# Second projection of the final feed-forward layer: two token tiles per PSUM bank, banks alternating by chunk, and paired residual adds and output stores

A Trainium2 kernel in raw Bass, reviewed for correctness before it was run.

## The reference

~~~python
import numpy as np
import jax
import jax.numpy as jnp
def _softmax(x, axis=-1):
    return jax.nn.softmax(x, axis=axis)
def _gelu(x):
    return jax.nn.gelu(x, approximate=True)
def _silu(x):
    return jax.nn.silu(x)
def _sigmoid(x):
    return jax.nn.sigmoid(x)
def _layernorm(x, axis=-1, eps=1e-05):
    m = jnp.mean(x, axis=axis, keepdims=True)
    v = jnp.var(x, axis=axis, keepdims=True)
    return (x - m) / jnp.sqrt(v + eps)
def _scatter_add(tgt, idx, src, axis=0):
    return tgt.at[idx].add(src)
def _segment_sum(src, seg, n):
    return jax.ops.segment_sum(src, seg, n)
kernel_name = 'mk_flamingo_gated_d2_seqx_r8_c0b0f7'
def setup_inputs(seed: int=0):
    np.random.seed(seed)
    _w = jnp.asarray
    def _rec_inputs():
        import jax
        import jax.numpy as jnp
        _rk = jax.random.key(seed)
        x = 7.22e-05 + 1 * jax.random.normal(jax.random.fold_in(_rk, 1), (64, 64, 256), jnp.float32)
        _lenS = 64 - jax.random.randint(jax.random.fold_in(_rk, 7), (64,), 0, max(1, 64 // 4) + 1, jnp.int32)
        _lenS2 = 64 - jax.random.randint(jax.random.fold_in(_rk, 8), (64,), 0, max(1, 64 // 4) + 1, jnp.int32)
        _ctx_512P = jax.random.normal(jax.random.fold_in(_rk, 11), (64, 16, 64), jnp.float32)
        _ctx_512c = jax.random.dirichlet(jax.random.fold_in(_rk, 511), 0.3 * jnp.ones((16,), jnp.float32), (64, 64))
        _ctx_512t = jnp.einsum('bsk,bkd->bsd', _ctx_512c, _ctx_512P)
        _ctx_512t = _ctx_512t * jax.lax.rsqrt(jnp.mean(jnp.square(_ctx_512t)) + 1e-12) * 0.953939
        ctx_512 = -0.000514642 + 1.00011 * (_ctx_512t + 0.3 * jax.random.normal(jax.random.fold_in(_rk, 611), (64, 64, 64), jnp.float32))
        _g = jax.random.normal(jax.random.fold_in(_rk, 9001), (2, 2), jnp.float32)
        _g = jnp.sign(_g) * jnp.maximum(jnp.abs(_g), 1.0) + (_g == 0) * 1.0
        g_xattn = _g[0]
        g_ffn = _g[1]
        return (x, ctx_512, g_xattn, g_ffn)
    x, ctx_512, g_xattn, g_ffn = _rec_inputs()
    def _L0_xattn_setup():
        import jax, jax.numpy as jnp
        import numpy as np
        B, S, E = (2, 256, 256)
        QH, KVH = (32, 8)
        D = E // QH
        G = QH // KVH
        DROPOUT = 1.0
        key = jax.random.key(seed)
        k1, k2, k3 = jax.random.split(key, 3)
        q = jax.random.normal(k1, (B, S, E), dtype=jnp.float32)
        k = jax.random.normal(k2, (B, S, E // G), dtype=jnp.float32)
        v = jax.random.normal(k3, (B, S, E // G), dtype=jnp.float32)
        return {'q': q, 'k': k, 'v': v}
    _L0_xattn_all = _L0_xattn_setup()
    _L0_xattn_in = {k: v for k, v in _L0_xattn_all.items() if k in ()}
    del _L0_xattn_all
    def _L0_ffn_setup():
        import jax, jax.numpy as jnp
        import numpy as np
        H = 256
        E = 64
        I = 64
        SI = 64
        TOP_K = 8
        B, T = (2, 64)
        key = jax.random.key(seed)
        ks = jax.random.split(key, 8)
        s = 0.02
        return {'h': jax.random.normal(ks[0], (B, T, H), jnp.float32), 'gate_w': jax.random.normal(ks[1], (E, H), jnp.float32) * s, 'gu_w': jax.random.normal(ks[2], (E, 2 * I, H), jnp.float32) * s, 'dp_w': jax.random.normal(ks[3], (E, H, I), jnp.float32) * s, 'sh_gate_w': jax.random.normal(ks[4], (SI, H), jnp.float32) * s, 'sh_up_w': jax.random.normal(ks[5], (SI, H), jnp.float32) * s, 'sh_down_w': jax.random.normal(ks[6], (H, SI), jnp.float32) * s, 'sh_gate1_w': jax.random.normal(ks[7], (1, H), jnp.float32) * s}
    _L0_ffn_all = _L0_ffn_setup()
    _L0_ffn_in = {k: v for k, v in _L0_ffn_all.items() if k in ('gate_w', 'gu_w', 'dp_w', 'sh_gate_w', 'sh_up_w', 'sh_down_w', 'sh_gate1_w')}
    del _L0_ffn_all
    def _L1_xattn_setup():
        import jax, jax.numpy as jnp
        import numpy as np
        import math
        D_MODEL = 256
        N_HEADS = 16
        N_GROUPS = 4
        HEADS_PER_GROUP = N_HEADS // N_GROUPS
        HEAD_DIM = D_MODEL // N_HEADS
        B, S = (2, 256)
        key = jax.random.key(seed)
        k1, k2, k3, k4, k5 = jax.random.split(key, 5)
        q = jax.random.normal(k1, (B, S, D_MODEL), dtype=jnp.float32)
        k = jax.random.normal(k2, (B, S, N_GROUPS * HEAD_DIM), dtype=jnp.float32)
        v = jax.random.normal(k3, (B, S, N_GROUPS * HEAD_DIM), dtype=jnp.float32)
        lim = 1.0 / math.sqrt(D_MODEL)
        Wc = jax.random.uniform(k4, (D_MODEL, D_MODEL), minval=-lim, maxval=lim, dtype=jnp.float32)
        bc = jax.random.uniform(k5, (D_MODEL,), minval=-lim, maxval=lim, dtype=jnp.float32)
        return {'q': q, 'k': k, 'v': v, 'Wc': Wc, 'bc': bc}
    _L1_xattn_all = _L1_xattn_setup()
    _L1_xattn_in = {k: v for k, v in _L1_xattn_all.items() if k in ('Wc', 'bc')}
    del _L1_xattn_all
    def _L1_ffn_setup():
        import jax, jax.numpy as jnp
        import numpy as np
        FP8_MAX = 448.0
        def _fp8_matmul(x2d, w):
            scale_x = jnp.maximum(jnp.max(jnp.abs(x2d)) / FP8_MAX, 1e-06)
            scale_w = jnp.maximum(jnp.max(jnp.abs(w)) / FP8_MAX, 1e-06)
            x8 = (x2d / scale_x).astype(jnp.float8_e4m3fn)
            w8 = (w / scale_w).astype(jnp.float8_e4m3fn)
            out = jnp.matmul(x8.astype(x2d.dtype), w8.astype(x2d.dtype).T)
            return out * (scale_x * scale_w)
        key = jax.random.key(seed)
        k1, k2, k3 = jax.random.split(key, 3)
        dim = 256
        B, S = (4, 256)
        x = jax.random.normal(k1, (B, S, dim), dtype=jnp.float32)
        std = 0.5 * dim ** (-0.5)
        w_fc = jax.random.normal(k2, (4 * dim, dim), dtype=jnp.float32) * std
        w_proj = jax.random.normal(k3, (dim, 4 * dim), dtype=jnp.float32) * std
        return {'x': x, 'w_fc': w_fc, 'w_proj': w_proj}
    _L1_ffn_all = _L1_ffn_setup()
    _L1_ffn_in = {k: v for k, v in _L1_ffn_all.items() if k in ('w_fc', 'w_proj')}
    del _L1_ffn_all
    return {'x': x, 'ctx_512': ctx_512, 'g_xattn': g_xattn, 'g_ffn': g_ffn, 'L0_ffn_gate_w': _L0_ffn_in['gate_w'], 'L0_ffn_gu_w': _L0_ffn_in['gu_w'], 'L0_ffn_dp_w': _L0_ffn_in['dp_w'], 'L0_ffn_sh_gate_w': _L0_ffn_in['sh_gate_w'], 'L0_ffn_sh_up_w': _L0_ffn_in['sh_up_w'], 'L0_ffn_sh_down_w': _L0_ffn_in['sh_down_w'], 'L0_ffn_sh_gate1_w': _L0_ffn_in['sh_gate1_w'], 'L1_xattn_Wc': _L1_xattn_in['Wc'], 'L1_xattn_bc': _L1_xattn_in['bc'], 'L1_ffn_w_fc': _L1_ffn_in['w_fc'], 'L1_ffn_w_proj': _L1_ffn_in['w_proj']}
def reference(x, ctx_512, g_xattn, g_ffn, L0_ffn_gate_w, L0_ffn_gu_w, L0_ffn_dp_w, L0_ffn_sh_gate_w, L0_ffn_sh_up_w, L0_ffn_sh_down_w, L0_ffn_sh_gate1_w, L1_xattn_Wc, L1_xattn_bc, L1_ffn_w_fc, L1_ffn_w_proj):
    import jax
    import jax.numpy as jnp
    def _L0_xattn_ref(q, k, v):
        import jax, jax.numpy as jnp
        import numpy as np
        B, S, E = (2, 256, 256)
        QH, KVH = (32, 8)
        D = E // QH
        G = QH // KVH
        DROPOUT = 1.0
        b, s, _ = q.shape
        qh = q.reshape(b, s, KVH, G, D).transpose(0, 2, 3, 1, 4)
        kh = k.reshape(b, s, KVH, D).transpose(0, 2, 1, 3)
        vh = v.reshape(b, s, KVH, D).transpose(0, 2, 1, 3)
        scale = 1.0 / jnp.sqrt(jnp.float32(D))
        scores = jnp.einsum('bkgsd,bktd->bkgst', qh, kh) * scale
        attn = jax.nn.softmax(scores, axis=-1) / DROPOUT
        out = jnp.einsum('bkgst,bktd->bkgsd', attn, vh)
        return out.transpose(0, 3, 1, 2, 4).reshape(b, s, E)
    def _L0_ffn_ref(h, gate_w, gu_w, dp_w, sh_gate_w, sh_up_w, sh_down_w, sh_gate1_w):
        import jax, jax.numpy as jnp
        import numpy as np
        H = 256
        E = 64
        I = 64
        SI = 64
        TOP_K = 8
        B, T = (2, 64)
        Bb, Tt, Hh = h.shape
        x = h.reshape(Bb * Tt, Hh)
        N = x.shape[0]
        logits = x @ gate_w.T
        topv, topi = jax.lax.top_k(logits, TOP_K)
        rw = jax.nn.softmax(topv.astype(jnp.float32), axis=-1).astype(x.dtype)
        W = jnp.zeros((N, E), x.dtype).at[jnp.arange(N)[:, None], topi].set(rw)
        gu = jnp.einsum('nh,eih->nei', x, gu_w)
        gate, up = (gu[..., :I], gu[..., I:])
        inter = jax.nn.silu(gate) * up
        inter_w = inter * W[:, :, None]
        out = jnp.einsum('nei,ehi->nh', inter_w, dp_w)
        sh_inter = jax.nn.silu(x @ sh_gate_w.T) * (x @ sh_up_w.T)
        sh_out = sh_inter @ sh_down_w.T
        sh_g = jax.nn.sigmoid(x @ sh_gate1_w.T)
        out = out + sh_g * sh_out
        return out.reshape(Bb, Tt, Hh)
    def _L1_xattn_ref(q, k, v, Wc, bc):
        import jax, jax.numpy as jnp
        import numpy as np
        import math
        D_MODEL = 256
        N_HEADS = 16
        N_GROUPS = 4
        HEADS_PER_GROUP = N_HEADS // N_GROUPS
        HEAD_DIM = D_MODEL // N_HEADS
        B, S = (2, 256)
        b, s, _ = q.shape
        qh = q.reshape(b, s, N_GROUPS, HEADS_PER_GROUP, HEAD_DIM).transpose(0, 2, 3, 1, 4)
        kh = k.reshape(b, s, N_GROUPS, HEAD_DIM).transpose(0, 2, 1, 3)
        vh = v.reshape(b, s, N_GROUPS, HEAD_DIM).transpose(0, 2, 1, 3)
        scale = 1.0 / math.sqrt(HEAD_DIM)
        scores = jnp.einsum('bghsd,bgtd->bghst', qh, kh) * scale
        probs = jax.nn.softmax(scores, axis=-1)
        out = jnp.einsum('bghst,bgtd->bghsd', probs, vh)
        out = out.transpose(0, 3, 1, 2, 4).reshape(b, s, D_MODEL)
        return out @ Wc.T + bc
    def _L1_ffn_ref(x, w_fc, w_proj):
        import jax, jax.numpy as jnp
        import numpy as np
        FP8_MAX = 448.0
        def _fp8_matmul(x2d, w):
            scale_x = jnp.maximum(jnp.max(jnp.abs(x2d)) / FP8_MAX, 1e-06)
            scale_w = jnp.maximum(jnp.max(jnp.abs(w)) / FP8_MAX, 1e-06)
            x8 = (x2d / scale_x).astype(jnp.float8_e4m3fn)
            w8 = (w / scale_w).astype(jnp.float8_e4m3fn)
            out = jnp.matmul(x8.astype(x2d.dtype), w8.astype(x2d.dtype).T)
            return out * (scale_x * scale_w)
        shape = x.shape
        x2d = x.reshape(-1, shape[-1])
        h = _fp8_matmul(x2d, w_fc)
        h = jnp.square(jax.nn.relu(h))
        out = _fp8_matmul(h, w_proj)
        return out.reshape(*shape[:-1], -1)
    x = x + jnp.tanh(g_xattn[0]) * _L0_xattn_ref(_layernorm(x, axis=-1), ctx_512, ctx_512)
    x = x + jnp.tanh(g_ffn[0]) * _L0_ffn_ref(_layernorm(x, axis=-1), L0_ffn_gate_w, L0_ffn_gu_w, L0_ffn_dp_w, L0_ffn_sh_gate_w, L0_ffn_sh_up_w, L0_ffn_sh_down_w, L0_ffn_sh_gate1_w)
    x = x + jnp.tanh(g_xattn[1]) * _L1_xattn_ref(_layernorm(x, axis=-1), ctx_512, ctx_512, L1_xattn_Wc, L1_xattn_bc)
    x = x + jnp.tanh(g_ffn[1]) * _L1_ffn_ref(_layernorm(x, axis=-1), L1_ffn_w_fc, L1_ffn_w_proj)
    return x
_drawn_inputs = setup_inputs
def setup_inputs(seed=0):
    import zlib
    import numpy as np
    out = dict(_drawn_inputs(seed))
    spreads = {'g_ffn': (-1.0, 0.6)}
    factors = {'L0_ffn_gate_w': 8.0,
     'L0_ffn_gu_w': 8.0,
     'L0_ffn_dp_w': 8.0,
     'L0_ffn_sh_gate_w': 7.557,
     'L0_ffn_sh_up_w': 8.0,
     'L0_ffn_sh_down_w': 8.0,
     'L0_ffn_sh_gate1_w': 8.0,
     'L1_xattn_bc': 6.024}
    for name, (base, spread) in spreads.items():
        noise = np.random.default_rng([zlib.crc32(name.encode()), seed]).standard_normal(out[name].shape)
        drawn = base * np.exp(spread * noise) if base else spread * noise
        out[name] = jnp.asarray(drawn.astype(out[name].dtype))
    for name, factor in factors.items():
        out[name] = (out[name] * factor).astype(out[name].dtype)
    return out
~~~

## The kernel before

This version passed the check below.

Parts that the change does not touch are left out, as marked.

~~~python
from collections import namedtuple
import numpy as np
import concourse.bass as bass
from concourse import mybir
ALU = mybir.AluOpType
ACT = mybir.ActivationFunctionType
AX = mybir.AxisListType
F32 = mybir.dt.float32
F16 = mybir.dt.float16
BF16 = mybir.dt.bfloat16
RMAX = bass.bass_isa.ReduceOp.max
P = 128
B, S, H = 64, 64, 256
C = 64
NT = B * S // P
G = 4
E, I = 64, 64
NPAIR = E // 2
CH = 512
NCH = B * S // CH
TPC = CH // P
KT = H // P
FF = 1024
NF = FF // P
LATE = 20
NWB = 4
WPART = {LATE + 4 + 2 * n: n for n in range(4)}
PW = KT * 2 * P + H
SMW = 4 * 64
EPS = 1e-5
FP8_MAX = 448.0
GRID = float(2 ** 20)
FLOOR = 1.5 * 2.0 ** 14
LAST = (NT, NT + 2)
LAYERS = ((8, 8), (4, 16))
# ... lines 36 to 89 left out
def flamingo_block(nc, x_in, ctx, ctxT, gates, consts, wpairs, wsmall, wshdown, wc_in, bc_in, wfc_in, wproj_in, out):
    sb = lambda name, shape, dt=F32: nc.alloc_sbuf_tensor(name, shape, dt)
    sem = nc.alloc_semaphore
    cols, CW = const_columns()
    x = sb("x", [P, NT, H])
    cst = sb("cst", [P, CW])
    region = sb("region", [P, NPAIR * PW * 2], F16)
    WH = region[:, 0:NPAIR * PW].rearrange("p (n w) -> p n w", w=PW)
    WL = region[:, NPAIR * PW:2 * NPAIR * PW].rearrange("p (n w) -> p n w", w=PW)
    V = sb("V", [P, B, C])
    KH = sb("KH", [P, B, S], F16)
    KL = sb("KL", [P, B, S], F16)
# ... lines 102 to 109 left out
    AM, HM, FS = sb("AM", [P, NT]), sb("HM", [P, NCH * NF]), sb("FS", [P, 24])
# ... lines 111 to 116 left out
    used = [0]
    def carve(shape, dt=F32):
        n = int(np.prod(shape))
        size = 4 if dt == F32 else 2
# ... lines 121 to 134 left out
    XG = [carve([G, C + W0]) for _ in range(2)]
    Q1 = [carve([G, P], F16) for _ in range(2)]
    Q2 = [carve([G, P], F16) for _ in range(2)]
    KD1 = [carve([2, 8 * S], F16) for _ in range(2)]
    KD2 = [carve([2, 8 * S], F16) for _ in range(2)]
    VD = [carve([2, 4 * W0]) for _ in range(2)]
    EX = [carve([512]) for _ in range(4)]
    PVS = carve([G, P])
    RC = carve([G, 8])
    ON = [carve([H]) for _ in range(2)]
    ont_at = used[0]
    stage = [carve([PW]) for _ in range(2)]
    used[0] = ont_at
    ONT = [carve([KT, P]) for _ in range(2)]
    XD = [carve([H]) for _ in range(2)]
    used[0] = 0
    XNH, XNL = carve([KT, CH], F16), carve([KT, CH], F16)
    XCH, XCL = carve([KT, CH], F16), carve([KT, CH], F16)
    WNT = carve([CH])
    LOOP = Router(*(carve([n]) for n in (H, E, E, E, E, E, 2 * E, 8, 1, 1, 1)))
    SL = [carve([CH]) for _ in range(2)]
    IN = [carve([CH]) for _ in range(2)]
    IH = [carve([CH], F16) for _ in range(3)]
    IL = [carve([CH], F16) for _ in range(3)]
    SG = carve([CH])
    DT = carve([KT, CH])
    WB = [carve([CH]) for _ in range(NWB)]
    FIRSTS = [Router((SL + IN)[i][:, 0:H], *(WB[i][:, n * E:(n + 1) * E] for n in range(5)), WB[i][:, 5 * E:7 * E],
                     *(WB[i][:, 7 * E + a:7 * E + z] for a, z in ((0, 8), (8, 9), (9, 10), (10, 11)))) for i in range(TPC)]
    routing = nc.dram_tensor("routing", (NCH, E, CH), F32, kind="Internal").ap()
    used[0] = 0
    R, HS, CC, UU = ([carve([CH]) for _ in range(4)] for _ in range(4))
    YO = [carve([H]) for _ in range(TPC)]
    CX = [arena[:, n * 2 * CH:(n + 1) * 2 * CH] for n in range(2)]
    UX = [arena[:, n * 2 * CH:(n + 1) * 2 * CH] for n in range(2, 4)]
    fr = region[:, :].bitcast(F32)
    XF = fr[:, 0:KT * NT * P].rearrange("p (k n) -> p k n", k=KT)
    WF = fr[:, 0:KT * FF]
    WP = fr[:, 2048:2048 + NF * H]
    wc = fr[:, 22528:23040].rearrange("p (k h) -> p k h", k=KT)
    bc, bcg = fr[:, 23040:23296], fr[:, 23296:23552]
    hb = region[:, 24576:].bitcast(BF16)
    CW8, UW8 = ([fr[:, 12288 + 1024 * n:12288 + 1024 * (n + 1)] for n in (2 * m, 2 * m + 1)] for m in range(2))
    X8 = hb[:, 0:KT * NT * P].rearrange("p (k n) -> p k n", k=KT)
    WF8 = hb[:, 8192:8192 + KT * FF].rearrange("p (k f) -> p k f", k=KT)
    WP8 = hb[:, 10240:10240 + NF * H].rearrange("p (f h) -> p f h", f=NF)
    H8 = [hb[:, 12288 + 4096 * n:12288 + 4096 * (n + 1)].rearrange("p (f t) -> p f t", f=NF) for n in range(2)]
    bank = [nc.alloc_psum_tensor(f"bank{n}", [P, 512], F32) for n in range(8)]
    def cv(name):
        a, w = cols[name]
        return cst[:, a:a + w]
    ident = cv("ident")
    d_small, d_late, d_w = (sem(n) for n in ("d_small", "d_late", "d_w"))
    d_stage = [sem(f"d_stage{n}") for n in range(2)]
    d_wb = [sem(f"d_wb{i}") for i in range(NWB)]
    routed = sem("routed")
    d_x, d_kt, d_ctx = ([sem(f"{n}{part}") for part in range(parts)] for n, parts in (("d_x", 3), ("d_kt", 2), ("d_ctx", 2)))
    FIRST = ((0, 8), (8, B))
    PIECES = (FIRST[0],) + tuple((8 + 14 * n, 22 + 14 * n) for n in range(4))
    d_wsm, d_wf, d_wp = (sem(n) for n in ("d_wsm", "d_wf", "d_wp"))
    stored = [sem(f"stored{i}") for i in range(TPC)]
    kt_hi, kv_ready, kv_ones, tanh_done = sem("kt_hi"), sem("kv_ready"), sem("kv_ones"), sem("tanh_done")
    whi_done, wlo_done = sem("whi_done"), sem("wlo_done")
    sm_hi, sm_ready, bcg_done, half_set = sem("sm_hi"), sem("sm_ready"), sem("bcg_done"), sem("half_set")
    side_v, side_s = sem("side_vector"), sem("side_sync")
    lnames = ("stats", "mv", "ve", "rs", "twice", "out")
    LNA = {n: sem("ln_" + n) for n in lnames}
    LND = {n: sem("lnd_" + n) for n in lnames}
    names = ("t1_ready", "q_hi", "q_ready", "kd_ready", "kl_ready", "bias_in", "vd_set", "vd_ready", "mx_ready", "mx_done", "t2_ready", "q2_ready",
             "sc_ready", "ex_ready", "pv_ready", "pvs_ready", "ot_ready", "rc_done", "on_ready",
             "ont_ready", "onts_ready", "y_ready", "x_done")
    A = [{n: sem(f"{n}{layer}") for n in names} for layer in range(2)]
    KF = region[:, NPAIR * PW * 2 - 2 * B * S:].bitcast(F32)
    smf = region[:, NPAIR * PW * 2 - 2 * B * S - 2 * (KT * SMW + H):NPAIR * PW * 2 - 2 * B * S].bitcast(F32)
    STAT_BASE = [0, NT, 2 * NT, 0]
    LNS = [LNA, LNA, LNA, LND]
    xv = x_in.rearrange("(n p) h -> p n h", p=P)
    ov = out.rearrange("(n p) h -> p n h", p=P)
    def tile_x(t):
        return x[:, bass.ds(t, 1), :].rearrange("p a h -> p (a h)") if not known(t) else x[:, t, :]
    def attention_shape(layer):
        nk, d = LAYERS[layer]
# ... lines 217 to 221 left out
    M = {n: sem("m_" + n) for n in mnames}
    ST = NPAIR + 1
    fnames = ("tp_ready", "xf_ready", "am_done", "amx", "ams", "abs_ready", "c_done", "sx_ready", "u_done", "x8_ready",
              "wam", "wamx", "was", "wabs", "wc_done", "wu_done", "w8_ready", "hm_done", "hmx",
              "hr", "fs", "h_ready", "r_ready", "hs_ready", "hc_done", "hu_done", "h8_ready", "y_ready", "y_done")
    F = {n: sem("f_" + n) for n in fnames}
    with nc.Block() as block:
        @block.sync
        def _(sp):
# ... lines 231 to 252 left out
            with sp.Fori(2, NPAIR - 1, 2) as n:
                for j in range(2):
                    sp.wait_ge(wlo_done, n + j - 1)
                    stand_alone(sp, side_s)
                    sp.dma_start(stage[j], wpairs[:, bass.ds(n + j, 1), :].rearrange("p a w -> p (a w)")).then_inc(d_w, 16)
                    sp.wait_ge(d_w, 16 * (n + j - 1))
                    stand_alone(sp, side_s)
            sp.wait_ge(A[0]["x_done"], NT)
            sp.wait_ge(wlo_done, NPAIR)
            def route(c):
                sp.wait_ge(M["wts_ready"], (c + 1) * TPC)
                stand_alone(sp, side_s)
                sp.dma_start(routing[bass.ds(c, 1)].rearrange("a e t -> (a e) t"), WNT[0:E, :]).then_inc(routed, 16)
                sp.wait_ge(routed, 16 * (c + 1))
                stand_alone(sp, side_s)
            def spread(c, back, ahead):
                for s in range(NPAIR):
                    if not ahead and s == LATE - 2:
                        sp.wait_ge(M["dn_done"], c * ST + -(-4096 * 2 // PW))
                        sp.dma_start(WF, wfc_in).then_inc(d_wf, 16)
                        sp.dma_start(WP, wproj_in).then_inc(d_wp, 16)
                    if back or s >= NWB:
                        sp.wait_ge(M["in_ready"], c * ST + s + 1 - NWB - (s < NWB))
                        stand_alone(sp, side_s)
                    for half in range(2):
                        sp.dma_start(WB[s % NWB][half * I:(half + 1) * I, :],
                                     routing[bass.ds(c, 1), 2 * s + half, :].to_broadcast([I, CH])).then_inc(d_wb[s % NWB], 16)
                if ahead:
                    route(c + 1)
            route(0)
            chunks(sp, spread)
            sp.wait_ge(M["dn_done"], NCH * ST)
            sp.dma_start(wc, wc_in).then_inc(d_late, 16)
            sp.dma_start(bc, bc_in.rearrange("(a d) -> a d", a=1).to_broadcast([P, H])).then_inc(d_late, 16)
            with sp.Fori(0, NCH) as c:
                for i in range(TPC):
                    sp.wait_ge(F["y_done"], c * TPC + i + 1)
                    stand_alone(sp, side_s)
                    sp.dma_start(ov[:, bass.ds(c * TPC + i, 1), :].rearrange("p a h -> p (a h)"), YO[i]).then_inc(stored[i], 16)
            for i in range(TPC):
                sp.wait_ge(stored[i], 16 * NCH)
        @block.gpsimd
        def _(pool):
            pool.memset(neghalf[:, :], -0.5).then_inc(half_set, 1)
            pool.memset(epsilon[:, :], EPS).then_inc(half_set, 1)
            pool.wait_ge(half_set, 2)
            pool.memset(KL[C:P, :, :].rearrange("p b t -> p (b t)"), 1.0).then_inc(kv_ones, 1)
            pool.wait_ge(kv_ones, 1)
            def rstd(t, j, layer):
                n, l = STAT_BASE[layer] + t + 1, LNS[layer]
                pool.wait_ge(l["mv"], n)
                pool.tensor_tensor(ve[:, j, :], mv[:, j, 1:2], epsilon[:, :], ALU.add).then_inc(l["ve"], 1)
                pool.wait_ge(l["ve"], n)
                pool.tensor_tensor(rs[:, j, :], ve[:, j, :], neghalf[:, :], ALU.pow).then_inc(l["rs"], 1)
            def attention(layer, a):
                nk, d, npair, w, _, _ = attention_shape(layer)
                mask, neg = cv(f"mask{layer}"), cv(f"neg{layer}")
                vmask, ones = cv(f"vmask{layer}"), cv(f"ones{layer}")
                if layer == 0:
                    pool.wait_ge(d_small, 16 * 3)
                else:
# ... lines 314 to 318 left out
                def diagonal(t, dst, keys, m, done):
                    for b in range(2):
                        pool.tensor_tensor(dst[:, b, 0:nk * S].rearrange("p (k t) -> p k t", k=nk),
                                           keys[:, bass.ds(t * 2 + b, 1), :].to_broadcast([P, nk, S]),
                                           m.unsqueeze(2).to_broadcast([P, nk, S]), ALU.mult).then_inc(done, 1)
                def step(t, j):
                    if inside(t + 2):
# ... lines 326 to 337 left out
                    if layer == 1 and inside(t):
                        pool.wait_ge(LNA["out"], STAT_BASE[2] + t + 1)
                        pool.tensor_tensor(tile_x(t), tile_x(t), bcg, ALU.add).then_inc(a["bias_in"], 1)
                    if inside(t + 2):
                        if past(t, 0):
                            pool.wait_ge(a["pv_ready"], t + 1)
                        for b in range(2):
                            pool.tensor_tensor(VD[j][:, b, 0:npair * w].rearrange("p (n w) -> p n w", w=w)[:, :, 0:C],
                                               V[:, bass.ds((t + 2) * 2 + b, 1), :].to_broadcast([P, npair, C]),
                                               vmask.rearrange("p (n c) -> p n c", c=C), ALU.mult).then_inc(a["vd_ready"], 1)
                sweep(pool, step, LAST[layer])
            attention(0, A[0])
# ... lines 350 to 354 left out
            def chunk(c, back, ahead):
                for s in range(ST):
                    low(c * ST + s + 1, s)
                    if not ahead and s == LATE + 2:
                        pool.wait_ge(F["wam"], 2)
                        pool.partition_all_reduce(FS[:, 4:6], FS[:, 1:3], P, RMAX).then_inc(F["wamx"], 1)
                    if ahead and s % 8 == 0 and s < NPAIR:
                        i = s // 8
                        rstd((c + 1) * TPC + i, i % 2, 1)
            chunks(pool, chunk)
            attention(1, A[1])
            pool.wait_ge(F["am_done"], NT + 1)
            pool.partition_all_reduce(FS[:, 3:4], FS[:, 0:1], P, RMAX).then_inc(F["amx"], 1)
            def rounded_x(c, j):
                if past(c, 1):
                    pool.wait_ge(F["sx_ready"], c)
                    pool.wait_ge(F["c_done"], c + 1)
                    pool.tensor_tensor(UX[j], UX[j], CX[j], ALU.add).then_inc(F["u_done"], 1)
                pool.wait_ge(F["u_done"], c + 1)
                pool.tensor_tensor(X8[:, :, bass.ds(c * CH, CH)], UX[j].rearrange("p (k t) -> p k t", k=KT),
                                   CX[j].rearrange("p (k t) -> p k t", k=KT), ALU.subtract).then_inc(F["x8_ready"], 1)
            tiles(pool, NCH, rounded_x)
            pool.wait_ge(F["hr"], 1)
            pool.partition_all_reduce(FS[:, 7:8], FS[:, 6:7], P, RMAX).then_inc(F["hmx"], 1)
            def rounded(c, j):
                if past(c, 2):
                    pool.wait_ge(F["y_ready"], (c - 1) * TPC)
                for f in range(NF):
                    pool.wait_ge(F["hu_done"], c * NF + f + 1)
                    pool.tensor_tensor(H8[j][:, f, :], UU[f % 4], CC[f % 4], ALU.subtract).then_inc(F["h8_ready"], 1)
            tiles(pool, NCH, rounded)
        @block.scalar
        def _(act):
            act.wait_ge(d_small, 16 * 3)
            act.activation(tg[:, :], gate[:, :], ACT.Tanh).then_inc(tanh_done, 1)
            def high_keys(n):
                b0, b1 = PIECES[n]
                act.wait_ge(d_kt[min(n, 1)], 32)
                act.copy(KH[:, b0:b1, :].rearrange("p b t -> p (b t)"), KF[:, b0 * S:b1 * S]).then_inc(kt_hi, 1)
            high_keys(0)
            def attention(layer, a):
                nk, d, npair, w, nmx, nsc = attention_shape(layer)
                def exps(t, j, u):
                    n = t * 2 * nsc + u
                    back = 4 // (2 * nsc)
                    if past(t, back):
                        act.wait_ge(a["pv_ready"], t - back + 1)
                    act.wait_ge(a["sc_ready"], n + 1)
                    act.activation(EX[(u + (0 if nsc == 2 else 2 * j)) % 4], bank[4 + u % 2][:, :], ACT.Exp,
                                   scale=d ** -0.5).then_inc(a["ex_ready"], 1)
                def step(t, j):
# ... lines 406 to 408 left out
                    if layer == 0 and inside(t):
                        if known(t) and t < 2:
                            act.wait_ge(d_stage[t], 16)
                        else:
                            act.wait_ge(d_w, 16 * (t - 1))
                        act.copy(WH[:, bass.ds(t, 1), :].rearrange("p a w -> p (a w)"), stage[j]).then_inc(whi_done, 1)
                    if inside(t):
                        for u in range(nsc, 2 * nsc):
# ... lines 417 to 436 left out
                    if layer == 1 and inside(t - 3):
                        act.wait_ge(F["tp_ready"], t - 2)
                        act.copy(XF[:, :, bass.ds((t - 3) * P, P)], bank[0][:, 0:H].rearrange("p (k t) -> p k t", k=KT)).then_inc(F["xf_ready"], 1)
                sweep(act, step, LAST[layer])
            attention(0, A[0])
# ... lines 442 to 462 left out
            def chunk(c, back, ahead):
# ... lines 464 to 480 left out
                for s in range(ST):
# ... lines 482 to 497 left out
                    elif s in WPART:
# ... lines 499 to 502 left out
                        src = (WF, WP)[n // 2][:, (n % 2) * 2 * CH:(n % 2 + 1) * 2 * CH]
                        act.activation(CW8[n % 2], src, ACT.Abs, scale=FS[:, 18 + n // 2:19 + n // 2]).then_inc(F["wabs"], 1)
                high(ST - 1)
                if not ahead:
# ... lines 507 to 511 left out
            def magnitudes(c, j):
                if past(c, 2):
                    act.wait_ge(F["x8_ready"], c - 1)
                act.activation(CX[j].rearrange("p (k t) -> p k t", k=KT), XF[:, :, bass.ds(c * CH, CH)], ACT.Abs,
                               scale=FS[:, 17:18]).then_inc(F["abs_ready"], 1)
                if past(c, 1):
                    act.activation(UX[j].rearrange("p (k t) -> p k t", k=KT), XF[:, :, bass.ds(c * CH, CH)], ACT.Copy,
                                   scale=FS[:, 11:12]).then_inc(F["sx_ready"], 1)
            tiles(act, NCH, magnitudes)
            act.wait_ge(F["fs"], 1)
            def squares(c, j):
# ... lines 523 to 528 left out
                for f in range(NF):
                    if past(c, 1) or f >= 4:
                        act.wait_ge(F["hs_ready"], c * NF + f - 3)
                    act.wait_ge(F["h_ready"], NCH * NF + c * NF + f + 1)
                    act.activation(R[f % 4], bank[f % 4][:, :], ACT.Relu, scale=FS[:, 16:17]).then_inc(F["r_ready"], 1)
                    if f:
                        square(f - 1)
# ... lines 536 to 538 left out
        def _(dve):
# ... lines 540 to 552 left out
            def stats(t, j, layer):
                n, l = STAT_BASE[layer] + t + 1, LNS[layer]
                dve.bn_stats(st[:, j, :], tile_x(t)).then_inc(l["stats"], 1)
                dve.wait_ge(l["stats"], n)
                stand_alone(dve, side_v)
                dve.bn_aggr(mv[:, j, :], st[:, j, :]).then_inc(l["mv"], 1)
            def norm(t, j, layer, dst, src):
                l = LNS[layer]
                dve.wait_ge(l["rs"], STAT_BASE[layer] + t + 1)
                for d in dst[:-1]:
                    dve.tensor_scalar(d, src, mv[:, j, 0:1], rs[:, j, :], ALU.subtract, ALU.mult).then_inc(l["twice"], 1)
                dve.tensor_scalar(dst[-1], src, mv[:, j, 0:1], rs[:, j, :], ALU.subtract, ALU.mult).then_inc(l["out"], 1)
            def biggest(dst, src, done):
                dve.tensor_reduce(dst, src, AX.X, ALU.max, apply_absolute_value=True).then_inc(done, 1)
            def weight_scales(s):
# ... lines 568 to 573 left out
                else:
                    dve.wait_ge(F["wamx"], 1)
                    dve.tensor_scalar(FS[:, 9:11], FS[:, 4:6], 1.0 / FP8_MAX, 1e-6, ALU.mult, ALU.max).then_inc(F["was"], 1)
                    dve.wait_ge(F["was"], 1)
                    dve.reciprocal(FS[:, 12:14], FS[:, 9:11]).then_inc(F["was"], 1)
                    dve.wait_ge(F["was"], 2)
                    dve.tensor_scalar(FS[:, 18:20], FS[:, 12:14], GRID, None, ALU.mult).then_inc(F["was"], 1)
            def quantise(src, inv, cc, uu, n, kind):
                dve.wait_ge(F[{"w": "wabs", "": "abs_ready"}[kind]], n + 1)
                dve.tensor_scalar(cc, cc, FLOOR, None, ALU.max).then_inc(F[kind + "c_done"], 1)
                dve.wait_ge(F[kind + "c_done"], n + 1)
                dve.scalar_tensor_tensor(uu, src, inv, cc, ALU.mult, ALU.add).then_inc(F[kind + "u_done"], 1)
            def attention(layer, a):
                nk, d, npair, w, nmx, nsc = attention_shape(layer)
# ... lines 588 to 592 left out
                else:
                    dve.wait_ge(M["ft_done"], NT)
                    dve.wait_ge(d_late, 16 * 2)
                    dve.tensor_scalar(bcg, bc, tg[:, 1:2], None, ALU.mult).then_inc(bcg_done, 1)
                    dve.wait_ge(bcg_done, 1)
                def heads(ap):
# ... lines 599 to 605 left out
                def step(t, j):
# ... lines 607 to 616 left out
                    if inside(t - 1):
# ... lines 618 to 620 left out
                        dve.tensor_tensor(heads(ON[1 - j]), o[:, :, 0:C].rearrange("p g (k d) -> p g k d", d=d),
                                          RC[:, :, 0:nk].unsqueeze(3).to_broadcast([P, G, nk, d]), ALU.mult).then_inc(a["on_ready"], 1)
                    if layer == 1 and inside(t - 2):
                        dve.wait_ge(a["x_done"], t - 1)
# ... lines 625 to 632 left out
                    if inside(t - 1) and layer == 0:
                        dve.wait_ge(a["on_ready"], t)
                        dve.scalar_tensor_tensor(tile_x(t - 1), ON[1 - j], tg[:, 0:1], tile_x(t - 1), ALU.mult, ALU.add).then_inc(a["x_done"], 1)
                    if layer == 0 and inside(t):
                        dve.wait_ge(whi_done, t + 1)
                        dve.tensor_tensor(WL[:, bass.ds(t, 1), :].rearrange("p a w -> p (a w)"), stage[j],
                                          WH[:, bass.ds(t, 1), :].rearrange("p a w -> p (a w)"), ALU.subtract).then_inc(wlo_done, 1)
                    if inside(t + 2):
                        dve.wait_ge(a["q_hi"], t + 3)
# ... lines 642 to 652 left out
                    if layer == 1 and inside(t - 2):
                        dve.wait_ge(LND["out"], t - 1)
                        dve.tensor_reduce(AM[:, bass.ds(t - 2, 1)], XD[j], AX.X, ALU.max, apply_absolute_value=True).then_inc(F["am_done"], 1)
                    if inside(t - 1) and layer == 1:
                        dve.wait_ge(a["y_ready"], t)
                        dve.wait_ge(a["bias_in"], t)
                        dve.scalar_tensor_tensor(tile_x(t - 1), bank[1][:, 0:H], tg[:, 1:2], tile_x(t - 1), ALU.mult, ALU.add).then_inc(a["x_done"], 1)
                    if layer == 0 and known(t) and -1 <= t < 3:
                        low_keys(t + 2)
# ... lines 662 to 671 left out
            def prep(t, i, slot, r, bk):
# ... lines 673 to 690 left out
                def without_top():
                    dve.wait_ge(M["v8_done"], t + 1)
                    dve.tensor_scalar(r.nv, r.v8[:, 0:1], -1.0, None, ALU.mult).then_inc(M["nv_done"], 1)
                    dve.match_replace(r.mr, r.v8, r.lg, -3.0e38).then_inc(M["mr_done"], 1)
                def mask():
                    dve.wait_ge(M["mr_done"], t + 1)
                    dve.tensor_tensor(r.mk, r.mr, r.lg, ALU.not_equal).then_inc(M["mk_done"], 1)
                def masked():
                    dve.wait_ge(M["mk_done"], t + 1)
                    dve.wait_ge(M["ex_done"], t + 1)
                    dve.tensor_tensor(r.wu, r.exl, r.mk, ALU.mult).then_inc(M["wu_done"], 1)
                def total():
                    dve.wait_ge(M["wu_done"], t + 1)
                    dve.tensor_reduce(r.su, r.wu, AX.X, ALU.add).then_inc(M["su_done"], 1)
                def inverse():
                    dve.wait_ge(M["su_done"], t + 1)
                    dve.reciprocal(r.ri, r.su).then_inc(M["ri_done"], 1)
                def divide():
                    dve.wait_ge(M["ri_done"], t + 1)
                    dve.tensor_scalar(r.wd.rearrange("p (a e) -> p a e", a=2), r.wu.unsqueeze(1).to_broadcast([P, 2, E]),
                                      r.ri, None, ALU.mult).then_inc(M["wd_done"], 1)
                return (measure,), (normalise,), (turn,), (take, top, without_top, mask), (masked, total, inverse, divide)
            def hand_over(c):
# ... lines 714 to 725 left out
            def hand_back(t, bk=bank[7]):
                dve.wait_ge(M["ft_ready"], t + 1)
                dve.tensor_tensor(tile_x(t), tile_x(t), bk[:, 0:H], ALU.add).then_inc(M["ft_done"], 1)
            def chunk(c, back, ahead):
                base = c * ST
                for s in range(ST):
# ... lines 732 to 736 left out
                    dve.tensor_tensor(SL[s % 2][0:rows, :], bank[2 + s % 2][0:rows, :], SL[s % 2][0:rows, :],
                                      ALU.mult).then_inc(M["ut_done"], 1)
                    dve.wait_ge(M["ut_done"], base + s + 1)
                    if back or s >= 2:
# ... lines 741 to 744 left out
                    else:
                        dve.wait_ge(M["sg_ready"], c + 1)
                        w = SG[0:I, :]
                    dve.tensor_tensor(IN[s % 2][0:rows, :], SL[s % 2][0:rows, :], w, ALU.mult).then_inc(M["in_ready"], 1)
                    i, at = s // 8, s % 8
                    if back and at == 2:
# ... lines 751 to 770 left out
            dve.wait_ge(F["am_done"], NT)
            biggest(FS[:, 0:1], AM[:, :], F["am_done"])
            dve.wait_ge(F["amx"], 1)
            dve.tensor_scalar(FS[:, 8:9], FS[:, 3:4], 1.0 / FP8_MAX, 1e-6, ALU.mult, ALU.max).then_inc(F["ams"], 1)
            dve.wait_ge(F["ams"], 1)
            dve.reciprocal(FS[:, 11:12], FS[:, 8:9]).then_inc(F["ams"], 1)
            dve.wait_ge(F["ams"], 2)
            dve.tensor_scalar(FS[:, 17:18], FS[:, 11:12], GRID, None, ALU.mult).then_inc(F["ams"], 1)
            dve.tensor_tensor(FS[:, 16:17], FS[:, 8:9], FS[:, 9:10], ALU.mult).then_inc(F["ams"], 1)
            dve.wait_ge(F["ams"], 4)
            def round_x(c, j):
# ... lines 782 to 784 left out
                if known(c) and c == 0:
                    quantise(XF[:, :, 0:CH], FS[:, 11:12], both(CX[j]), both(UX[j]), c, "")
                else:
                    dve.wait_ge(F["abs_ready"], c + 1)
                    dve.tensor_scalar(CX[j], CX[j], FLOOR, None, ALU.max).then_inc(F["c_done"], 1)
            def first_pass(c, j):
                if not known(c) or c + 1 < NCH:
                    round_x(c + 1, 1 - j)
                for f in range(NF):
                    dve.wait_ge(F["h_ready"], c * NF + f + 1)
                    dve.tensor_reduce(HM[:, bass.ds(c * NF + f, 1)], bank[f % 4][:, :], AX.X, ALU.max).then_inc(F["hm_done"], 1)
            round_x(0, 0)
            tiles(dve, NCH, first_pass, 2)
            dve.wait_ge(F["hm_done"], NCH * NF)
            dve.tensor_reduce(FS[:, 6:7], HM[:, :], AX.X, ALU.max).then_inc(F["hr"], 1)
            dve.wait_ge(F["hmx"], 1)
            dve.tensor_scalar(FS[:, 20:21], FS[:, 7:8], 0.0, FS[:, 16:17], ALU.max, ALU.mult).then_inc(F["ams"], 1)
            dve.wait_ge(F["ams"], 5)
            dve.tensor_tensor(FS[:, 21:22], FS[:, 20:21], FS[:, 20:21], ALU.mult).then_inc(F["ams"], 1)
            dve.wait_ge(F["ams"], 6)
            dve.tensor_scalar(FS[:, 20:21], FS[:, 21:22], 1.0 / FP8_MAX, 1e-6, ALU.mult, ALU.max).then_inc(F["ams"], 1)
            dve.wait_ge(F["ams"], 7)
            dve.reciprocal(FS[:, 21:22], FS[:, 20:21]).then_inc(F["ams"], 1)
            dve.tensor_scalar(FS[:, 23:24], FS[:, 20:21], FS[:, 10:11], tg[:, 3:4], ALU.mult, ALU.mult).then_inc(F["ams"], 1)
            dve.wait_ge(F["ams"], 9)
            dve.tensor_scalar(FS[:, 22:23], FS[:, 21:22], GRID, None, ALU.mult).then_inc(F["fs"], 1)
            dve.wait_ge(F["fs"], 1)
            def rounding(c, j):
                for f in range(NF):
                    n = c * NF + f
                    dve.wait_ge(F["hs_ready"], n + 1)
                    if past(c, 1) or f >= 4:
                        dve.wait_ge(F["h8_ready"], n - 3)
                    dve.tensor_scalar(CC[f % 4], HS[f % 4], FS[:, 22:23], FLOOR, ALU.mult, ALU.max).then_inc(F["hc_done"], 1)
                    dve.wait_ge(F["hc_done"], n + 1)
                    dve.scalar_tensor_tensor(UU[f % 4], HS[f % 4], FS[:, 21:22], CC[f % 4],
                                             ALU.mult, ALU.add).then_inc(F["hu_done"], 1)
                if past(c, 1):
                    finish(c - 1)
            def finish(c):
                for i in range(TPC):
                    n = c * TPC + i
                    dve.wait_ge(F["y_ready"], n + 1)
                    if past(c, 1):
                        dve.wait_ge(stored[i], 16 * c)
                    dve.scalar_tensor_tensor(YO[i], bank[4 + i][:, 0:H], FS[:, 23:24], tile_x(n), ALU.mult, ALU.add).then_inc(F["y_done"], 1)
            tiles(dve, NCH, rounding)
            finish(NCH - 1)
        @block.tensor
        def _(pe):
            def attention(layer, a):
                nk, d, npair, w, nmx, nsc = attention_shape(layer)
                gpu = G // nmx
                if layer == 0:
                    pe.wait_ge(d_small, 16 * 3)
                else:
                    pe.wait_ge(M["ft_done"], NT)
                ln = STAT_BASE[0 if layer == 0 else 2]
                def maxima(t, j, u):
                    n = t * nmx + u
                    if past(t, 1) or u >= 2:
                        pe.wait_ge(a["mx_done"], n - 1)
                    for g in range(gpu):
                        for b in range(2):
                            mm = pe.matmul(bank[2 + u % 2][b * S:(b + 1) * S, g * nk * S:(g + 1) * nk * S],
                                           Q1[j][:, u * gpu + g, b * S:(b + 1) * S], KD1[j][:, b, 0:nk * S],
                                           start=True, stop=True)
                    mm.then_inc(a["mx_ready"], 1)
                def scores(t, j, u):
# ... lines 854 to 875 left out
                def step(t, j):
# ... lines 877 to 930 left out
                    if inside(t - 1) and layer == 1:
                        pe.wait_ge(a["onts_ready"], t)
                        pe.wait_ge(a["q2_ready"], min(t + 2, NT) if known(t) else t + 2)
                        for k in range(KT):
                            mm = pe.matmul(bank[1][:, 0:H], ONT[1 - j][:, k, :], wc[:, k, :], start=(k == 0), stop=(k == KT - 1))
                        mm.then_inc(a["y_ready"], 1)
                    if layer == 1 and inside(t - 3):
                        pe.wait_ge(LND["out"], t - 2)
# ... lines 939 to 1057 left out
            chunks(pe, chunk)
            pe.wait_ge(M["sl_ready"], NCH * ST)
            pe.wait_ge(M["ut_done"], NCH * ST)
            pe.wait_ge(M["dt_ready"], KT * NCH)
            for i in range(TPC):
                for k in range(KT):
                    mm = pe.transpose(bank[i][:, k * P:(k + 1) * P], DT[:, k, i * P:(i + 1) * P], ident)
                mm.then_inc(M["ft_ready"], 1)
            attention(1, A[1])
            pe.wait_ge(F["w8_ready"], 4)
            def hidden(c, f, free):
                if past(c, 1) or f >= 4:
                    pe.wait_ge(free, c * NF + f - 3)
                for k in range(KT):
                    mm = pe.matmul(bank[f % 4][:, :], WF8[:, k, f * P:(f + 1) * P], X8[:, k, bass.ds(c * CH, CH)],
                                   start=(k == 0), stop=(k == KT - 1))
                mm.then_inc(F["h_ready"], 1)
            def first_pass(c, j):
                pe.wait_ge(F["x8_ready"], c + 1)
                for f in range(NF):
                    hidden(c, f, F["hm_done"])
            def project(c, j):
                pe.wait_ge(F["h8_ready"], (c + 1) * NF)
                for i in range(TPC):
                    if past(c, 1):
                        pe.wait_ge(F["y_done"], c * TPC + i - 3)
                    for f in range(NF):
                        mm = pe.matmul(bank[4 + i][:, 0:H], H8[j][:, f, i * P:(i + 1) * P], WP8[:, f, :], start=(f == 0), stop=(f == NF - 1))
                    mm.then_inc(F["y_ready"], 1)
            def second_pass(c, j):
                for f in range(NF):
                    hidden(c, f, F["r_ready"])
                if past(c, 1):
                    project(c - 1, 1 - j)
            tiles(pe, NCH, first_pass)
            pe.wait_ge(F["hm_done"], NCH * NF)
            tiles(pe, NCH, second_pass)
            project(NCH - 1, (NCH - 1) % 2)
def kernel(**inputs):
    import concourse.bacc as bacc
    from concourse.bass_utils import run_bass_kernel_spmd as run
    a = {k: np.asarray(v) for k, v in inputs.items()}
    ctx = a["ctx_512"]
    def by_k(w):
        return w.T.reshape(KT, P, -1).transpose(1, 0, 2)
    gu = a["L0_ffn_gu_w"].reshape(NPAIR, 2, 2, I, KT, P).transpose(5, 0, 4, 2, 1, 3).reshape(P, NPAIR, KT * 2 * P)
    dp = a["L0_ffn_dp_w"].reshape(NPAIR, 2, H, I).transpose(1, 3, 0, 2).reshape(P, NPAIR, H)
    small = np.concatenate([by_k(a["L0_ffn_gate_w"]), by_k(a["L0_ffn_sh_gate_w"]), by_k(a["L0_ffn_sh_up_w"]),
                            by_k(np.broadcast_to(a["L0_ffn_sh_gate1_w"], (E, H)))], axis=2)
    arrays = {
# ... lines 1108 to 1118 left out
        "wfc": by_k(a["L1_ffn_w_fc"]).reshape(P, KT * FF),
        "wproj": a["L1_ffn_w_proj"].T.reshape(NF, P, H).transpose(1, 0, 2).reshape(P, NF * H),
    }
    nc = bacc.Bacc("TRN2", target_bir_lowering=False, num_devices=1)
    data, args = {}, {}
    for name, v in arrays.items():
        v = np.ascontiguousarray(v)
        data[f"in_{name}"] = v
        args[name] = nc.dram_tensor(f"in_{name}", v.shape, mybir.dt.from_np(v.dtype), kind="ExternalInput").ap()
    out = nc.dram_tensor("out", (B * S, H), F32, kind="ExternalOutput").ap()
# ... lines 1129 to 1133 left out
~~~

## The change

The output projection now packs two 128-token tiles side by side into one PSUM bank, so a chunk of four tiles needs two banks, and even and odd chunks alternate between banks 4–5 and 6–7. The Vector engine finishes two tiles with one 512-wide residual add, and the sync queue stores both with one DMA. This halves the instruction, semaphore and DMA counts of the tail. It also lets the projection of one chunk start before the previous chunk has been drained.

~~~diff
--- before.py
+++ after.py
@@ -163,9 +163,9 @@
                      *(WB[i][:, 7 * E + a:7 * E + z] for a, z in ((0, 8), (8, 9), (9, 10), (10, 11)))) for i in range(TPC)]
     routing = nc.dram_tensor("routing", (NCH, E, CH), F32, kind="Internal").ap()
     used[0] = 0
     R, HS, CC, UU = ([carve([CH]) for _ in range(4)] for _ in range(4))
-    YO = [carve([H]) for _ in range(TPC)]
+    YO = [carve([2 * H]) for _ in range(2)]
     CX = [arena[:, n * 2 * CH:(n + 1) * 2 * CH] for n in range(2)]
     UX = [arena[:, n * 2 * CH:(n + 1) * 2 * CH] for n in range(2, 4)]
     fr = region[:, :].bitcast(F32)
     XF = fr[:, 0:KT * NT * P].rearrange("p (k n) -> p k n", k=KT)
@@ -191,9 +191,9 @@
     d_x, d_kt, d_ctx = ([sem(f"{n}{part}") for part in range(parts)] for n, parts in (("d_x", 3), ("d_kt", 2), ("d_ctx", 2)))
     FIRST = ((0, 8), (8, B))
     PIECES = (FIRST[0],) + tuple((8 + 14 * n, 22 + 14 * n) for n in range(4))
     d_wsm, d_wf, d_wp = (sem(n) for n in ("d_wsm", "d_wf", "d_wp"))
-    stored = [sem(f"stored{i}") for i in range(TPC)]
+    stored = [sem(f"stored{i}") for i in range(2)]
     kt_hi, kv_ready, kv_ones, tanh_done = sem("kt_hi"), sem("kv_ready"), sem("kv_ones"), sem("tanh_done")
     whi_done, wlo_done = sem("whi_done"), sem("wlo_done")
     sm_hi, sm_ready, bcg_done, half_set = sem("sm_hi"), sem("sm_ready"), sem("bcg_done"), sem("half_set")
     side_v, side_s = sem("side_vector"), sem("side_sync")
@@ -284,13 +284,13 @@
             sp.wait_ge(M["dn_done"], NCH * ST)
             sp.dma_start(wc, wc_in).then_inc(d_late, 16)
             sp.dma_start(bc, bc_in.rearrange("(a d) -> a d", a=1).to_broadcast([P, H])).then_inc(d_late, 16)
             with sp.Fori(0, NCH) as c:
-                for i in range(TPC):
-                    sp.wait_ge(F["y_done"], c * TPC + i + 1)
+                for i in range(2):
+                    sp.wait_ge(F["y_done"], 2 * c + i + 1)
                     stand_alone(sp, side_s)
-                    sp.dma_start(ov[:, bass.ds(c * TPC + i, 1), :].rearrange("p a h -> p (a h)"), YO[i]).then_inc(stored[i], 16)
-            for i in range(TPC):
+                    sp.dma_start(ov[:, bass.ds(c * TPC + 2 * i, 2), :], YO[i].rearrange("p (a h) -> p a h", h=H)).then_inc(stored[i], 16)
+            for i in range(2):
                 sp.wait_ge(stored[i], 16 * NCH)
         @block.gpsimd
         def _(pool):
             pool.memset(neghalf[:, :], -0.5).then_inc(half_set, 1)
@@ -377,9 +377,9 @@
             pool.wait_ge(F["hr"], 1)
             pool.partition_all_reduce(FS[:, 7:8], FS[:, 6:7], P, RMAX).then_inc(F["hmx"], 1)
             def rounded(c, j):
                 if past(c, 2):
-                    pool.wait_ge(F["y_ready"], (c - 1) * TPC)
+                    pool.wait_ge(F["y_ready"], (c - 1) * 2)
                 for f in range(NF):
                     pool.wait_ge(F["hu_done"], c * NF + f + 1)
                     pool.tensor_tensor(H8[j][:, f, :], UU[f % 4], CC[f % 4], ALU.subtract).then_inc(F["h8_ready"], 1)
             tiles(pool, NCH, rounded)
@@ -819,18 +819,19 @@
                     dve.wait_ge(F["hc_done"], n + 1)
                     dve.scalar_tensor_tensor(UU[f % 4], HS[f % 4], FS[:, 21:22], CC[f % 4],
                                              ALU.mult, ALU.add).then_inc(F["hu_done"], 1)
                 if past(c, 1):
-                    finish(c - 1)
-            def finish(c):
-                for i in range(TPC):
-                    n = c * TPC + i
-                    dve.wait_ge(F["y_ready"], n + 1)
+                    finish(c - 1, 1 - j)
+            def finish(c, j):
+                for i in range(2):
+                    dve.wait_ge(F["y_ready"], 2 * c + i + 1)
                     if past(c, 1):
                         dve.wait_ge(stored[i], 16 * c)
-                    dve.scalar_tensor_tensor(YO[i], bank[4 + i][:, 0:H], FS[:, 23:24], tile_x(n), ALU.mult, ALU.add).then_inc(F["y_done"], 1)
+                    dve.scalar_tensor_tensor(YO[i], bank[4 + 2 * j + i][:, :], FS[:, 23:24],
+                                             x[:, bass.ds(c * TPC + 2 * i, 2), :].rearrange("p a h -> p (a h)"),
+                                             ALU.mult, ALU.add).then_inc(F["y_done"], 1)
             tiles(dve, NCH, rounding)
-            finish(NCH - 1)
+            finish(NCH - 1, (NCH - 1) % 2)
         @block.tensor
         def _(pe):
             def attention(layer, a):
                 nk, d, npair, w, nmx, nsc = attention_shape(layer)
@@ -1077,14 +1078,15 @@
                 for f in range(NF):
                     hidden(c, f, F["hm_done"])
             def project(c, j):
                 pe.wait_ge(F["h8_ready"], (c + 1) * NF)
+                if past(c, 2):
+                    pe.wait_ge(F["y_done"], 2 * c - 2)
                 for i in range(TPC):
-                    if past(c, 1):
-                        pe.wait_ge(F["y_done"], c * TPC + i - 3)
                     for f in range(NF):
-                        mm = pe.matmul(bank[4 + i][:, 0:H], H8[j][:, f, i * P:(i + 1) * P], WP8[:, f, :], start=(f == 0), stop=(f == NF - 1))
-                    mm.then_inc(F["y_ready"], 1)
+                        mm = pe.matmul(bank[4 + 2 * j + i // 2][:, (i % 2) * H:(i % 2 + 1) * H], H8[j][:, f, i * P:(i + 1) * P], WP8[:, f, :], start=(f == 0), stop=(f == NF - 1))
+                    if i % 2:
+                        mm.then_inc(F["y_ready"], 1)
             def second_pass(c, j):
                 for f in range(NF):
                     hidden(c, f, F["r_ready"])
                 if past(c, 1):
~~~

## The check

The check is the build for the chip, then a run in the instruction-level simulator with its race detector on. The run must end, and the outputs must be finite and agree with the reference within bounds. The ways it can end:

A. it passes
B. a data race: two accesses to the same memory (SBUF, PSUM or DRAM) that nothing orders, a PSUM bank conflict among them
C. a semaphore race: a wait that different increments can meet, or an increment or clear that is not ordered with a wait and can change what the wait sees
D. deadlock or hang: instructions wait on each other for ever, whether the build finds the cycle, the simulator stops, or the run times out
E. NaN or inf turns up in an output or on the way
F. wrong values: finite, but they differ from the reference by more than the check allows
G. a read of memory that was never written or still holds another tile's data, or an access out of bounds
H. the build refuses the kernel: no space, an operand or instruction that the hardware rules do not allow, or a check of the builder such as low-precision accumulation
I. the chip stops the program with an error

## The review, before the run

**PSUM banks 4–7.** `project(c, j)` writes `bank[4 + 2 * j + i // 2]` and `finish(c, j)` reads `bank[4 + 2 * j + i]`. The callers pass matching parities: `project(c - 1, 1 - j)` with `finish(c - 1, 1 - j)`, and `(NCH - 1) % 2` for both tail calls, which is 1 and selects banks 6–7.
- Reuse comes two chunks later. The PE waits for `y_done >= 2 * c - 2`. `finish(c-2)` ends at 2(c-2)+2 = 2c-2, so both old banks are drained.
- Chunk 0 skips the wait, and for chunk 1 it holds trivially. Their banks were last used in attention, and the `h8_ready` chain from Pool, DVE and ACT orders that.
- If `c` is a loop value equal to 1, the wait is for 0, which holds trivially and is not negative. The old `c * TPC + i - 3` already needed every such `c` to be at least 1.
- While DVE reads the chunk's first bank, the PE writes the second or the other parity's pair. Those are always different banks.

**Two groups in one bank.** Here `i` is the outer loop and `f` the inner one, so columns 0:256 finish all eight matmuls before columns 256:512 issue `start=True`. The Trainium skill's PSUM page says a starting matmul clears the bank's written bits but not its data. The left half is never accumulated again, so its sum survives. `maxima` already packs several starting matmuls into one bank.

**`y_ready`.** It is incremented when `i % 2` is 1, so twice per chunk.
- DVE waits for `2 * c + i + 1`. The increment sits on the last matmul of the pair, and matmuls complete in order, so both halves are ready.
- Pool reuses `H8[j]` after `(c - 1) * 2`, which is the end of `project(c-2)`, the previous reader of that buffer.
- No visible wait on `y_ready` or `y_done` keeps the old four-per-chunk count.

**`YO` and `stored`.** DVE overwrites `YO[i]` after `stored[i] >= 16 * c`, meaning the stores of chunks 0 to c-1 are complete.
- Sync issues the next store on that semaphore only after the `y_done` that follows this wait. One DMA per semaphore is in flight, so no partial counts mix.
- Eight trips give 128, which matches `16 * NCH`.
- The arena footprint is unchanged: 2 × 512 floats against 4 × 256.

**Deadlock.** In `second_pass(c)` the PE runs `hidden(c)` and then `project(c-1)`, which needs `finish(c-3)`. DVE did that at the end of `rounding(c-2)`. DVE's `finish(c-1)` needs `project(c-1)`, which besides `finish(c-3)` needs only chunk c's hidden matmuls and the earlier H8 rows. Pool's `rounded(c)` needs `project(c-2)`, issued after `hidden(c-1)`. No cycle appears, and the PE wait is looser than before.

**Loosened order.** Nothing else visible leaned on the old wait for `finish(c-1)`. Banks 0–3 are guarded by `r_ready`, H8 by `y_ready`, and `WP8` is only read.

**Indices and shapes.**
- Bank half `i` of the pair holds tiles 4c+2i and 4c+2i+1. The slice `bass.ds(c * TPC + 2 * i, 2)` selects the same tiles in `x` and `ov`; the largest end is 28+2+2 = 32 = NT.
- `x` is contiguous over its last two dimensions, so merging them is legal.
- Both DMA sides are [128, 2, 256].
- The add reads one PSUM and one SBUF operand of 512 fp32, exactly one bank.

**Numerics.** The matmuls, their order and the final multiply-add are the same per element.

**Least trusted place.** The `past(c, 2)` guard in `project`, with its shifted chunk index, deserves the least trust, because `tiles` is not shown. The parity and lower bound it needs are those that the existing `H8[j]` and `stored` waits already use.

Chances: A 0.90, B 0.03, C 0.01, D 0.02, E 0.005, F 0.015, G 0.005, H 0.01, I 0.005.

Forecast: A

## The result

The version passed the check.

## Which parts matter

Each of these was run through the same check:

- the change without its part at lines 288 to 292 (from `for i in range(TPC):`) of the kernel before: was refused by the build ("AssertionError: in_.size() = 65536, out.size() = 32768 in_.shape = (128, 512), out.shape = (128, 256) /   line 1131, in kernel: flamingo_block(nc, args["x"], args["ctx"], args["ctxT"], (args["g_xattn"], args["g_ffn"]), args["consts"], /   line 229, in flamingo_block: @block.sync")
- the change without its part at lines 823 to 832 (from `finish(c - 1)`) of the kernel before: was refused by the build ("AssertionError: scalar_tensor_tensor free size mismatch: AP[0] has 512 elements per partition, AP[1] has 256 elements per partition /   line 831, in _: tiles(dve, NCH, rounding) /   line 84, in tiles: body(1, 1)")
- the change without its part at lines 1081 to 1086 (from `for i in range(TPC):`) of the kernel before: read memory that it had not written, or went out of bounds ("RuntimeError: Attempt to read data for psum tensor bank7 (id: 8) accessed memory that's partially uninitialized")

## Why

**The bank layout and its reader agree, and the runs show they must change together.** `project` writes `bank[4 + 2 * j + i // 2][:, (i % 2) * H:(i % 2 + 1) * H]`, and `finish` reads `bank[4 + 2 * j + i][:, :]`. Tile 4c+2i therefore sits in the left half and tile 4c+2i+1 in the right.

With the old `project` put back, the projection wrote only columns 0 to 255 of each bank, and the run stopped with "psum tensor bank7 (id: 8) accessed memory that's partially uninitialized". In code order `finish(0, 0)` reads banks 4 and 5, and `finish(1, 1)` reads 6 and then 7. The full reads of 4, 5 and 6 come earlier and drew no report. The likely reason is older data in their right halves. Bank 4 or 5, for example, was read whole by the layer-one `Exp` (`bank[4 + u % 2][:, :]`). If so, the written-bytes check catches a half-written bank here only where part of the other half was never written before.

**The other two runs confirm the widths.** `YO` entries are now 512 wide.
- With the old store, the build refused a (128, 512) source for a (128, 256) destination.
- With the old `finish`, it refused 512 elements against 256.

The second trace also shows `body(1, 1)` from `tiles`: the second trip carries parity 1, and `past(1, 1)` holds there, since `finish` was reached.

**Two groups in one bank keep their sums.** The loop over `f` is inside the loop over `i`, so the left group has ended before the right group's `start=True`. With the loops exchanged, both groups would be open at once. The Trainium skill's PSUM page says the second start clears the first group's written bits, so a later matmul would overwrite instead of adding. That variant was not run.

**`y_ready` counts pairs everywhere.** `if i % 2:` gives two increments per chunk. `finish` waits for `2 * c + i + 1`, and Pool waits for `(c - 1) * 2`.

Pool's line was not among the runs, but the counts show what the old `(c - 1) * TPC` would do. In `rounded(3)`, Pool would stand at its first wait, for 8, before writing any of chunk 3's `H8`. `project(2)` leaves the count at 6. `project(3)` begins with `pe.wait_ge(F["h8_ready"], (c + 1) * NF)`, for 32, and the last eight of those come from `rounded(3)`. Pool's wait needs `project(3)`, and `project(3)` needs `rounded(3)`, so neither would ever proceed (not run).

**Bank reuse.** `project(c)` waits for `y_done` at 2c-2, which is the end of `finish(c-2)`, the previous reader of the same pair. Chunk 0 skips it, and for chunk 1 it holds trivially. That wait may be partly covered already: `h8_ready` for chunk c needs DVE's `hu_done` for chunk c, issued after `finish(c-2)`. Whether the race detector would accept that alone is not settled (not run).

**`YO` reuse.** `finish` overwrites `YO[i]` after `stored[i]` reaches 16c, meaning all earlier stores of that buffer are complete. The next store is issued only after the following `y_done`, so one DMA at a time counts on each semaphore. Eight trips give 128, the final wait.

**Not settled.** The passing run reported no conflicting use of these banks and semaphores by the lines left out, but it does not show which lines protect the first two chunks' banks. No timing is shown, so the gain is unproven.

## On a chip

No run on a chip and no timing is shown, so speed is open. The Trainium skill's PSUM page says the chip does not guard accumulation rules and that two engines on one bank and quadrant at once raise a collision; by the code, semaphores and the bank parity keep PE and DVE apart, and the groups in a bank run one after the other.

## The review in hindsight

The forecast was right. Much of it rested on the count conversion: `y_ready` twice per chunk, checked against both consumers, together with the sentence "No visible wait on `y_ready` or `y_done` keeps the old four-per-chunk count." The point that columns 0:256 finish all eight matmuls before the right half starts closed the accumulation question by loop order.

One step stayed an assertion: for chunks 0 and 1 it named "the `h8_ready` chain from Pool, DVE and ACT" without quoting the links. The pass agrees with it but does not isolate it. The least-trusted `past(c, 2)` guard rested on `tiles`, which is not shown; the trace line `body(1, 1)` later supported the parity that was assumed.

## What to carry to other kernels

When two tiles are packed into one bank or buffer, move the writer, the reader and the store together: here leaving out any one of the three failed the check. Recount every wait on a semaphore whose increments per trip changed, on all engines. Check that each accumulation group in a shared bank ends before the next one starts. Do not rely on an uninitialised-read check to catch a half-written PSUM bank, since a bank filled earlier in the kernel can hide it.
